# A change to a kernel

A Trainium2 kernel in Tile. Each change is traced through the code before it is run; then its result is given, and at the end why.

## The inputs

From the reference program:

~~~python
kernel_name = 'mk_prb_d2_jaxref_r4_28a8d3'
~~~

The reference program's inputs, by name, type and shape:

~~~text
L0_attn_hidden_states: float32 [4, 512, 512]
L0_attn_position_ids: int32 [4, 512]
L0_attn_q_w: float32 [512, 512]
L0_attn_k_w: float32 [512, 512]
L0_attn_v_w: float32 [512, 512]
L0_attn_o_w: float32 [512, 512]
L0_attn_W1: float32 [32, 16, 16]
L0_attn_b1: float32 [32, 1, 16]
L0_attn_ttt_norm_weight: float32 [32, 16]
L0_attn_ttt_norm_bias: float32 [32, 16]
L0_attn_ttt_lr_weight: float32 [32, 1, 512]
L0_attn_ttt_lr_bias: float32 [32, 1]
L0_attn_learnable_token_idx: float32 [16]
L0_attn_post_norm_weight: float32 [512]
L0_attn_post_norm_bias: float32 [512]
L0_ffn_gate_w: float32 [1408, 512]
L0_ffn_up_w: float32 [1408, 512]
L0_ffn_down_w: float32 [512, 1408]
L0_ffn_gate_s: float32 [1408]
L0_ffn_up_s: float32 [1408]
L0_ffn_down_s: float32 [512]
L1_attn_W_DKV: float32 [512, 128]
L1_attn_b_DKV: float32 [128]
L1_attn_W_UK: float32 [128, 2048]
L1_attn_b_UK: float32 [2048]
L1_attn_W_UV: float32 [128, 2048]
L1_attn_b_UV: float32 [2048]
L1_attn_W_DQ: float32 [512, 384]
L1_attn_b_DQ: float32 [384]
L1_attn_W_UQ: float32 [384, 2048]
L1_attn_b_UQ: float32 [2048]
L1_attn_W_QR: float32 [128, 64]
L1_attn_W_KR: float32 [128, 64]
L1_attn_W_O: float32 [2048, 512]
L1_attn_b_O: float32 [512]
L1_ffn_gate_up_proj: float32 [4, 512, 1024]
L1_ffn_down_proj: float32 [4, 512, 512]
~~~

## The kernel

This version passes the check below. Parts that the changes do not touch are left out, as marked.

~~~python
# ... lines 1 to 5 stand in the diff
from concourse import mybir
from concourse.masks import make_identity
from concourse._compat import with_exitstack
F32 = mybir.dt.float32
AF = mybir.ActivationFunctionType
ALU = mybir.AluOpType
AX = mybir.AxisListType
PSUM = bass.MemoryType.PSUM
P = 128
B, L, HS = 4, 512, 512
NT = B * L
NC = HS // P
NH, HD, K = 32, 16, 16
NM = L // K
NG = 16
W2 = NG * HD
CH = 4
CT = CH * K
NCHUNK = NM // CH
# ... lines 25 to 30 stand in the diff
NI = INTER // P
H, D, KVC, QC, RD = 16, 128, 128, 384, 64
HALF = RD // 2
THETA = 10000.0
NHG = 4
HPG = H // NHG
KQ = P - HALF
E, EI = 4, 512
@with_exitstack
def trunk_kernel(ctx: ExitStack, tc: tile.TileContext, a: dict, out: bass.AP):
    nc = tc.nc
    const = ctx.enter_context(tc.tile_pool(name="const", bufs=1))
    def load(pool, name, shape, src=None, eng=None):
# ... lines 44 to 82 stand in the diff
        ps_pj = px.enter_context(tc.tile_pool(name="b_pspj", bufs=2, space=PSUM))
        ps_ff = px.enter_context(tc.tile_pool(name="b_psff", bufs=2, space=PSUM))
        ps_dn = px.enter_context(tc.tile_pool(name="b_psdn", bufs=1, space=PSUM))
        ps_st = px.enter_context(tc.tile_pool(name="b_psst", bufs=1, space=PSUM))
        quarters = [slice(32 * q, 32 * q + 32) for q in range(4)]
        def mm(out, lhsT, rhs, start=True, stop=True):
# ... lines 89 to 230 stand in the diff
            tcols = slice(u * P, (u + 1) * P)
            def split(ap):
                return ap.rearrange("p (be al h d) -> p be al h d", be=NC, al=4, h=2)
            pk = psum()
            for be in range(NC):
                nc.tensor.transpose(pk[:, be * P : (be + 1) * P], k1[ch][:, be, tcols], ident)
            for h in range(2):
# ... lines 238 to 243 stand in the diff
            for h in range(2):
                nc.vector.tensor_add(
                    view[:, :, h, 64:128].rearrange("p be (al d) -> p be al d", d=HD),
# ... lines 247 to 252 stand in the diff
                    pl,
                    xTs[ch][:, c, tcols],
                    lrw[:, c, :].rearrange("p (al r) -> p r al", r=32)[:, :NS, :],
                    c == 0,
                    c == NC - 1,
                )
            nc.vector.tensor_add(t[:, :, 128:RW], pl, lrb_s)
            nc.scalar.activation(t[:, :, 128:RW], t[:, :, 128:RW], AF.Sigmoid)
            for b2 in range(2):
                for i in range(CH):
                    p0 = b2 * CT + i * K
# ... lines 264 to 269 stand in the diff
            ch, i = divmod(n, CH)
            kv = wk.tile([P, B, RW], F32, tag="kv", name=f"kv_{n}", bufs=3)
            nc.sync.dma_start(out=kv, in_=rows_d[ch][i].rearrange("s t b x -> (s t) b x"))
            def at(t, r):
                return t[r].rearrange("p be (b t) -> p b be t", b=B)[:, :, :, i * K : (i + 1) * K]
            sk = wk.tile([P, B, NC, 2, K], F32, tag="sk", name=f"sk_{n}")
            for h in range(2):
                nc.gpsimd.tensor_scalar_mul(sk[:, :, :, h, :], at(k1[ch], slice(0, P)), m2[:, h : h + 1])
            for al, r in enumerate(quarters):
                nc.gpsimd.tensor_copy(
                    wq_bd[r, :, al, HD:].rearrange("p (b be) t -> p b be t", b=B), at(q1[ch], r)
                )
            km = wk.tile([P, B, 4, 2, HD], F32, tag="km", name=f"km_{n}")
            for h in range(2):
                nc.gpsimd.tensor_scalar_mul(
# ... lines 285 to 289 left out
        def weights_out(n):
# ... lines 291 to 293 left out
            wh = wk.tile([P, NG, 2, HD], F32, tag="wh", name=f"wh_{n}")
# ... lines 295 to 297 left out
        def first_product(n, pre):
            pz = ps_st.tile([P, NG, 2 * HD], F32, tag="pz", name=f"pz_{n}")
# ... lines 300 to 310 left out
        def gradient(n, pz, pre):
# ... lines 312 to 327 left out
            def by_batch(ap):
                return ap.rearrange("p (b al) d -> p b (al d)", b=B)
# ... lines 330 to 343 left out
            nc.vector.scalar_tensor_tensor(u, xh, -1.0 / HD, u, ALU.mult, ALU.add)
            g = wk.tile([P, NG, HD], F32, tag="grad", name=f"grad_{n}")
            nc.vector.tensor_mul(g, u, spread(rl.rearrange("p b al -> p (b al)")))
            return g
        def update(n, g, pre):
            for be, r in enumerate(quarters):
                (nc.vector.tensor_copy if be < 2 else nc.scalar.copy)(g_bd[r, :, be, :], g[r])
            for b in range(B):
                for al, r in enumerate(quarters):
                    mm(
                        wacc[r, b].rearrange("p be d -> p (be d)"),
                        pre["km"][:, 4 * b + al, :],
                        g_bd[:, 4 * b + al].rearrange("p be d -> p (be d)"),
                        False,
                        True,
# ... lines 359 to 367 stand in the diff
            for be, r in enumerate(quarters):
                nc.vector.scalar_tensor_tensor(
                    a_bd[r, :, be, :K],
                    pz[r, :, HD:],
                    1.0,
                    mneg[r].unsqueeze(1).to_broadcast([32, NG, K]),
# ... lines 374 to 384 stand in the diff
                        a_bd[:, 4 * b + al],
                        False,
# ... lines 387 to 393 stand in the diff
            if i == CH - 1:
# ... lines 395 to 403 stand in the diff
                hid[ch] = wk.tile([P, NI, CW], F32, tag="hid", name=f"hid_{ch}", bufs=1)
            pf = ps_ff.tile([P, 2, CW], F32, tag="pf", name=f"pf_{ch}_{i}")
            for j, nm in enumerate(("wg", "wu")):
                w = wk.tile([P, NC, P], F32, tag=nm, name=f"{nm}_{ch}_{i}")
                nc.sync.dma_start(out=w, in_=a[nm][i])
                for c in range(NC):
                    mm(pf[:, j, :], w[:, c, :], xTs[ch][:, c, :], c == 0, c == NC - 1)
            sg = wk.tile([P, CW], F32, tag="sg", name=f"sg_{ch}_{i}")
            nc.scalar.activation(sg, pf[:, 0, :], AF.Silu, scale=gs[:, i : i + 1])
# ... lines 413 to 452 stand in the diff
                half = zb[:, 2 * j : 2 * j + 2].rearrange("p c t -> p (c t)")
                pv = psum()
                mm(pv, ones16, sq[:, 2 * j : 2 * j + 2].rearrange("p c t -> p (c t)"))
                rs = wk.tile([P, 512], F32, tag="pn_rs", name=f"pn_rs_{ch}_{j}", bufs=1)
                nc.scalar.activation(rs, pv, AF.Sqrt, bias=eps_ttt, scale=1.0)
                nc.vector.reciprocal(rs, rs)
                nc.vector.tensor_mul(half, half, rs)
            for be in range(NC):
                nc.scalar.activation(
# ... lines 462 to 472 stand in the diff
                for be in range(NC):
                    mm(pt[:, u : u + 1], sq[:, be, u * P : (u + 1) * P], onesd[:, :1], be == 0, be == NC - 1)
            nc.scalar.activation(rt, pt[:, :2], AF.Sqrt, bias=eps_ttt, scale=1.0)
            nc.vector.reciprocal(rt, rt)
            for u in range(2):
                po = psum()
                for be in range(NC):
                    mm(po, zb[:, be, u * P : (u + 1) * P], wo[:, be, :], be == 0, be == NC - 1)
                t = yf.pop((ch, u))
                nc.vector.scalar_tensor_tensor(t, po, rt[:, u : u + 1], t, ALU.mult, ALU.add)
                for b2 in range(2):
# ... lines 484 to 591 stand in the diff
                    nc.tensor.matmul(
                        po,
                        lhsT=inter[:, i, b * P : (b + 1) * P],
                        rhs=dn[:, i, :],
                        start=(i == 0),
                        stop=(i == EI // P - 1),
                    )
                nc.vector.tensor_add(y[b][:, e, :], po, y[b][:, e, :])
                nc.gpsimd.tensor_add(y[b][:, e, :], y[b][:, e, :], bo)
    with ExitStack() as px:
        one = px.enter_context(tc.tile_pool(name="e_one", bufs=1))
        wk = px.enter_context(tc.tile_pool(name="e_wk", bufs=2))
        ps_pj = px.enter_context(tc.tile_pool(name="e_pspj", bufs=3, space=PSUM))
        ps_sc = px.enter_context(tc.tile_pool(name="e_pssc", bufs=3, space=PSUM))
        ps_tr = px.enter_context(tc.tile_pool(name="e_pstr", bufs=2, space=PSUM))
        scale = 1.0 / math.sqrt(D)
# ... lines 608 to 613 left out
        def head_bias(name, wr):
            bias = load(one, name, [P, H])
            pb = ps_pj.tile([P, L], F32, tag="pj", name=f"pb_{name}")
# ... lines 617 to 623 left out
        for b in range(B):
            pt = ps_tr.tile([P, E, P], F32, tag="tr", name=f"lv_tr_{b}")
# ... lines 626 to 628 left out
        def turned(w, nm):
            pt = ps_tr.tile([P, HPG, P], F32, tag="tr", name=f"ptw_{nm}")
# ... lines 631 to 635 left out
        def group_weights(hg):
# ... lines 637 to 650 left out
            ow = wk.tile([P, HPG, HS], F32, tag="ow", name=f"ow_{hg}", bufs=1)
# ... lines 652 to 673 left out
        def queries_keys(hg, b, h, w):
            nm = f"{hg}_{b}_{h}"
# ... lines 676 to 691 left out
        def softmax(qT, kT, nm):
            pr = wk.tile([P, E, L], F32, tag="pr", name=f"prob_{nm}")
            for i in range(E):
                ps = ps_sc.tile([P, L], F32, tag="sc", name=f"sc_{nm}_{i}")
# ... lines 696 to 703 left out
        def context(pr, b, ctxT, h, nm):
            prT = wk.tile([P, E, L], F32, tag="prT", name=f"prT_{nm}")
            for i in range(E):
                pt = ps_tr.tile([P, E, P], F32, tag="tr", name=f"tr_{nm}_{i}")
# ... lines 708 to 716 left out
        def project_out(hg, b, w, ctxT):
            for e in range(E):
                po = ps_pj.tile([P, HS], F32, tag="pj", name=f"po_{hg}_{b}_{e}")
# ... lines 720 to 731 left out
        ws, cs, qk, probs = {}, {}, {}, {}
        ws[0] = group_weights(0)
        for i in range(len(units) + 2):
            if i < len(units):
                hg, b, h = units[i]
# ... lines 737 to 761 left out
        "tinv": np.tile((np.float32(1.0) / (i + 1).astype(np.float32))[None], (P, 1)),
# ... lines 763 to 767 left out
    hg, bp, h2 = np.meshgrid(np.arange(4), np.arange(2), np.arange(2), indexing="ij")
    head = hg.reshape(-1)[None, :] * 8 + q[:, None] * 2 + h2.reshape(-1)[None, :]
    w1 = inp["L0_attn_W1"][head, r16[:, None]].reshape(P, W2)
    b1 = inp["L0_attn_b1"][head, 0].reshape(P, W2)
    gamma = inp["L0_attn_ttt_norm_weight"][head].reshape(P, W2)
    beta = inp["L0_attn_ttt_norm_bias"][head].reshape(P, W2)
# ... lines 774 to 776 left out
    cols = (np.arange(H)[:, None] * D + perm[None, :]).reshape(-1)
# ... lines 778 to 834 left out
~~~

## The check

Each version is built for the chip and then run in the instruction-level simulator with its race detector on. The run must end, and the outputs must be finite and agree with the reference within bounds. A version can fail by a data race, a semaphore race, a deadlock, NaN or inf, wrong values, a read of memory that it has not written, or a refusal by the build. The simulator fills memory that was never written with NaN and refuses most reads of bytes that still belong to an earlier tile. Tile gives a tile its slot at its first write; tiles of one tag take their slots in the order in which the code first writes them, while other ready work may be reordered; a deadlock over slots is found when the kernel is built. The race detector takes semaphore waits and drains, with what follows from them, as order. Queue order serves between TensorE's matmuls and transposes, except in the row-tile case below; on another engine it does not order a compute instruction's write after an earlier compute instruction's read, whatever the distance. It also counts as data races, when nothing orders them, two engines on one PSUM bank and 32-partition quadrant, reads included; two matmuls from different row tiles of one tiling mode into one bank and quadrant; and two Pool instructions in which different Q7 cores both read or both write the same 16 partitions, the cores being counted from each operand's start partition. A wait on an engine's compute instruction covers its earlier compute instructions. Most reads of SBUF or PSUM bytes last written under another tensor's name are refused, padding included.

## Change 1, to the kernel above

~~~diff
--- before.py
+++ after.py
@@ -1,5 +1,6 @@
 import math
 from contextlib import ExitStack
+from itertools import chain
 import numpy as np
 import concourse.bass as bass
 import concourse.tile as tile
@@ -25,6 +26,8 @@
 CW = B * CT
 NS = 8
 RW = 2 * 64 + 4
+START = 17.0
+STEP_A, STEP_B, STEP_C = 11.0, 4.0, 8.0
 TTT_EPS = 1e-6
 LN_EPS = 1e-5
 INTER = 1408
@@ -44,39 +47,18 @@
         t = pool.tile(shape, F32, tag=name, name=name)
         (eng or nc.sync).dma_start(out=t, in_=a[name] if src is None else src)
         return t
-    def bcast_row(pool, name, n, src=None):
-        t = pool.tile([P, n], F32, tag=name, name=name)
-        row = a[name] if src is None else src
-        nc.gpsimd.dma_start(out=t, in_=row.unsqueeze(0).to_broadcast([P, n]))
-        return t
     ident = const.tile([P, P], F32, tag="ident", name="ident")
     make_identity(nc, ident)
     eps_ln = const.tile([P, 1], F32, tag="eps_ln", name="eps_ln")
     nc.vector.memset(eps_ln, LN_EPS)
     dram = ctx.enter_context(tc.tile_pool(name="dram", bufs=1, space=bass.MemoryType.DRAM))
     yd = dram.tile([B, L, HS], F32, tag="yd", name="yd")
+    xe_d = dram.tile([2 * NCHUNK, P, NC, E, 32], F32, tag="xe_d", name="xe_d")
+    bo = const.tile([P, HS], F32, tag="bo", name="bo")
     eps_ttt = const.tile([P, 1], F32, tag="eps_ttt", name="eps_ttt")
     nc.vector.memset(eps_ttt, TTT_EPS)
     def rows_of(ap, b):
         return ap[b].rearrange("(j e) d -> j e d", e=E)
-    def layernorm_T(src, wk, psp, b, put):
-        st = wk.tile([P, E, 6], F32, tag="ln_st", name=f"ln_st{b}")
-        mv = wk.tile([P, E, 2], F32, tag="ln_mv", name=f"ln_mv{b}")
-        for e in range(E):
-            nc.vector.bn_stats(out=st[:, e, :], in_=src[:, e, :])
-            nc.vector.bn_aggr(out=mv[:, e, :], in_=st[:, e, :])
-        rs = wk.tile([P, E], F32, tag="ln_rs", name=f"ln_rs{b}")
-        nc.scalar.activation(rs, mv[:, :, 1], AF.Sqrt, bias=eps_ln, scale=1.0)
-        nc.vector.reciprocal(rs, rs)
-        for e in range(E):
-            xn = wk.tile([P, HS], F32, tag="ln_xn", name=f"ln_xn{b}_{e}")
-            nc.vector.tensor_scalar(
-                xn, src[:, e, :], mv[:, e, 0:1], rs[:, e : e + 1], ALU.subtract, ALU.mult
-            )
-            pt = psp.tile([P, NC, P], F32, tag="ln_pt", name=f"ln_pt{b}_{e}")
-            for c in range(NC):
-                nc.tensor.transpose(pt[:, c, :], xn[:, c * P : (c + 1) * P], ident)
-            put(e, pt)
     with ExitStack() as px:
         one = px.enter_context(tc.tile_pool(name="b_one", bufs=1))
         wk = px.enter_context(tc.tile_pool(name="b_wk", bufs=2))
@@ -89,142 +71,108 @@
             nc.tensor.matmul(out, lhsT=lhsT, rhs=rhs, start=start, stop=stop, skip_group_check=True)
         def psum():
             return ps_pj.tile([P, 512], F32, tag="pj", name="pj")
-        def norm(ch):
-            xT = wk.tile([P, NC, CW], F32, tag="xT", name=f"xT{ch}", bufs=3)
-            for u in range(2):
-                xt = wk.tile([P, HS], F32, tag="xt", name=f"xt{ch}_{u}")
-                load_rows(xt, a["x"], ch, u)
-                st = wk.tile([P, 6], F32, tag="ln_st", name=f"ln_st{ch}_{u}")
-                mv = wk.tile([P, 2], F32, tag="ln_mv", name=f"ln_mv{ch}_{u}")
-                nc.vector.bn_stats(out=st, in_=xt)
-                nc.vector.bn_aggr(out=mv, in_=st)
-                rs = wk.tile([P, 1], F32, tag="ln_rs", name=f"ln_rs{ch}_{u}")
-                nc.scalar.activation(rs, mv[:, 1:2], AF.Sqrt, bias=eps_ln, scale=1.0)
-                nc.vector.reciprocal(rs, rs)
-                nc.vector.tensor_scalar(xt, xt, mv[:, 0:1], rs, ALU.subtract, ALU.mult)
-                pt = psum().rearrange("p (c t) -> p c t", c=NC)
-                for c in range(NC):
-                    nc.tensor.transpose(pt[:, c, :], xt[:, c * P : (c + 1) * P], ident)
-                nc.scalar.copy(xT[:, :, u * P : (u + 1) * P], pt)
-            return xT
+        xTs, xns = {}, {}
         def load_rows(t, src, ch, u):
             for b2 in range(2):
                 nc.sync.dma_start(
                     out=t[b2 * CT : (b2 + 1) * CT, :], in_=src[2 * u + b2, ch * CT : (ch + 1) * CT, :]
                 )
-        xTs = {0: norm(0)}
+        def row_norm(dst, src, nm):
+            st = wk.tile([P, 6], F32, tag="ln_st", name=f"ln_st{nm}")
+            mv = wk.tile([P, 2], F32, tag="ln_mv", name=f"ln_mv{nm}")
+            nc.vector.bn_stats(out=st, in_=src)
+            nc.vector.bn_aggr(out=mv, in_=st)
+            rs = wk.tile([P, 1], F32, tag="ln_rs", name=f"ln_rs{nm}")
+            nc.scalar.activation(rs, mv[:, 1:2], AF.Sqrt, bias=eps_ln, scale=1.0)
+            nc.vector.reciprocal(rs, rs)
+            nc.vector.tensor_scalar(dst, src, mv[:, 0:1], rs, ALU.subtract, ALU.mult)
+        def transposed(src):
+            pt = psum().rearrange("p (c t) -> p c t", c=NC)
+            for c in range(NC):
+                nc.tensor.transpose(pt[:, c, :], src[:, c * P : (c + 1) * P], ident)
+            return pt
+        def norm_rows(ch):
+            for u in range(2):
+                xt = wk.tile([P, HS], F32, tag="xt", name=f"xt{ch}_{u}", bufs=4)
+                load_rows(xt, a["x"], ch, u)
+                row_norm(xt, xt, f"{ch}_{u}")
+                xns[ch, u] = xt
+        def norm_turn(ch):
+            xTs[ch] = wk.tile([P, NC, CW], F32, tag="xT", name=f"xT{ch}", bufs=3)
+            for u in range(2):
+                nc.scalar.copy(xTs[ch][:, :, u * P : (u + 1) * P], transposed(xns.pop((ch, u))))
+                yield 0.6
+        norm_rows(0)
         wk_w = load(one, "wk", [P, NC, HS], a["wk"].rearrange("(c p) o -> p c o", p=P))
-        wv_w = load(one, "wv", [P, NC, HS], a["wv"].rearrange("(c p) o -> p c o", p=P), nc.scalar)
-        wq_w = load(one, "wq", [P, NC, HS], a["wq"].rearrange("(c p) o -> p c o", p=P))
-        lrw = load(one, "lrw", [P, NC, P], a["lrw"].rearrange("(c p) m -> p c m", p=P), nc.scalar)
-        lrb = bcast_row(one, "lrb", P, a["lrb"].rearrange("p o -> (p o)"))
-        m2 = load(one, "m2", [P, 2])
-        bones = load(one, "bones", [P, P])
-        cmask = load(one, "cmask", [P, 2, K])
-        tinv = load(one, "tinv", [P, K])
-        tok = bcast_row(one, "tok", K)
+        wv_w = load(one, "wv", [P, NC, HS], a["wv"].rearrange("(c p) o -> p c o", p=P))
         def by_head(name):
             return a[name].rearrange("(al r) (be bp h d) -> al r be bp h d", al=4, be=4, bp=2, h=2)[:, 0, :, 0]
-        def channel_row(name):
-            t = one.tile([P, NC, 4, 32], F32, tag=f"{name}_row", name=f"{name}_row")
-            for be in range(NC):
-                row = by_head(name)[:, be].rearrange("al h d -> al (h d)")
-                nc.gpsimd.dma_start(out=t[:, be], in_=row.unsqueeze(0).to_broadcast([P, 4, 32]))
-            return t.rearrange("p be al x -> p (be al x)")
-        def token_rows(name):
-            t = one.tile([P, 4, HD], F32, tag=f"{name}_tok", name=f"{name}_tok")
-            for be in range(NC):
-                for h in range(2):
-                    s = be * 2 + h
-                    nc.sync.dma_start(
-                        out=t[16 * s : 16 * s + 16], in_=by_head(name)[:, be, h].unsqueeze(0).to_broadcast([16, 4, HD])
-                    )
-            return t
-        def by_channel(name):
-            t = one.tile([P, NC], F32, tag=f"{name}_ch", name=f"{name}_ch")
-            for al in range(4):
-                nc.sync.dma_start(out=t[quarters[al], :], in_=by_head(name)[al].rearrange("be h d -> (h d) be"))
-            return t
-        gamma_row = channel_row("gamma")
-        gbeta_row = channel_row("beta")
-        g2 = token_rows("gamma")
-        b0 = token_rows("b1")
+        row = {nm: wk.tile([P, HS], F32, tag="yf", name=f"row_{nm}", bufs=4)[:1] for nm in ("gamma", "beta", "dsc", "small")}
+        rows_small = row["small"][:, : P + K]
+        for name in ("gamma", "beta"):
+            nc.scalar.dma_start(
+                out=row[name].rearrange("o (be al x) -> o be al x", be=NC, al=4),
+                in_=by_head(name).rearrange("al be h d -> be al (h d)").unsqueeze(0),
+            )
+        nc.scalar.dma_start(out=rows_small[:, :P], in_=a["lrb"].rearrange("p o -> o p"))
+        nc.scalar.dma_start(out=rows_small[:, P:], in_=a["tok"].unsqueeze(0))
+        bones = load(one, "bones", [P, P], eng=nc.scalar)
+        m2 = load(one, "m2", [P, 2], eng=nc.scalar)
+        gamma_row = wk.tile([P, HS], F32, tag="xr", name="gamma_row")
+        gbeta_row = one.tile([P, HS], F32, tag="gbeta_row", name="gbeta_row")
+        lrw = load(one, "lrw", [P, NC, P], a["lrw"].rearrange("(c p) m -> p c m", p=P))
+        wq_w = load(one, "wq", [P, NC, HS], a["wq"].rearrange("(c p) o -> p c o", p=P))
+        one_row = one.tile([1, P], F32, tag="one_row", name="one_row")
+        nc.vector.memset(one_row, 1.0)
+        def spread_row(dst, src):
+            pr = psum()[:, : src.shape[-1]]
+            mm(pr, one_row, src)
+            nc.vector.tensor_copy(dst, pr)
+        spread_row(gamma_row, row["gamma"])
+        spread_row(gbeta_row, row["beta"])
+        lrb = one.tile([P, P + K], F32, tag="lrb", name="lrb")
+        spread_row(lrb, rows_small)
+        tok = lrb[:, P:]
+        sel8 = one.tile([NS, P], F32, tag="sel8", name="sel8")
+        tok8 = one.tile([NS, 2, 4, HD], F32, tag="tok8", name="tok8")
+        for h in range(2):
+            r = slice(4 * h, 4 * h + 4)
+            nc.gpsimd.dma_start(
+                out=sel8[r], in_=a["bones"].rearrange("(be h r) p -> h be r p", be=4, h=2)[h, :, 0]
+            )
+            for j, name in enumerate(("gamma", "b1")):
+                nc.gpsimd.dma_start(out=tok8[r, j], in_=by_head(name)[:, :, h].rearrange("al be d -> be al d"))
         w0 = one.tile([P, NC, HD], F32, tag="w0", name="w0")
         for al in range(4):
             for h in range(2):
                 src = a["W1"].rearrange("p (be bp h d) -> p be bp h d", be=4, bp=2, h=2)
                 p0 = 32 * al + 16 * h
-                nc.scalar.dma_start(out=w0[p0 : p0 + 16], in_=src[32 * al : 32 * al + 16, :, 0, h, :])
+                nc.gpsimd.dma_start(out=w0[p0 : p0 + 16], in_=src[32 * al : 32 * al + 16, :, 0, h, :])
+        cmask = load(one, "cmask", [P, 2, K], eng=nc.gpsimd)
+        tinv = load(one, "tinv", [P, K], eng=nc.gpsimd)
+        by_tok = one.tile([P, 2, 4, HD], F32, tag="by_tok", name="by_tok")
         nc.vector.tensor_mul(gbeta_row, gbeta_row, gamma_row)
         nc.vector.tensor_sub(wv_w, wk_w, wv_w)
         nc.vector.tensor_mul(wv_w, wv_w, gamma_row.unsqueeze(1).to_broadcast([P, NC, HS]))
         lrb_s = one.tile([P, NS, 4], F32, tag="lrb_s", name="lrb_s")
-        nc.vector.tensor_copy(lrb_s, lrb.rearrange("p (al r) -> p r al", r=32)[:, :NS, :])
-        nc.vector.tensor_add(tok, tok, tinv)
-        nc.vector.tensor_scalar(tok, tok, 0.0, 1.0 / HD, ALU.max, ALU.mult)
-        ntok = one.tile([P, 1], F32, tag="ntok", name="ntok")
-        nc.vector.tensor_scalar_mul(ntok, tok[:, K - 1 : K], -1.0)
-        m2n = one.tile([P, 2], F32, tag="m2n", name="m2n")
-        nc.vector.tensor_scalar_mul(m2n, m2, ntok)
-        mneg = one.tile([P, K], F32, tag="mneg", name="mneg")
-        nc.vector.tensor_add(mneg, cmask[:, 0, :], cmask[:, 1, :])
-        nc.vector.tensor_mul(mneg, mneg, tok)
-        nc.vector.tensor_mul(g2, g2, g2)
-        def centre(t):
-            s = one.tile([P, 4], F32, tag="cen", name="cen")
-            nc.vector.tensor_reduce(s, t, AX.X, ALU.add)
-            nc.vector.scalar_tensor_tensor(
-                t, s.unsqueeze(2).to_broadcast([P, 4, HD]), -1.0 / HD, t, ALU.mult, ALU.add
-            )
-        centre(w0)
-        centre(b0)
-        wacc = ps_st.tile([P, B, NC, HD], F32, tag="wacc", name="wacc")
-        mm(wacc, ident, w0.unsqueeze(1).to_broadcast([P, B, NC, HD]))
-        gsum = one.tile([P, B, 4, HD], F32, tag="gsum", name="gsum")
-        nc.vector.tensor_scalar_mul(gsum, b0.unsqueeze(1).to_broadcast([P, B, 4, HD]), 1.0 / HD)
-        def zeroed(name, shape):
-            t = one.tile(shape, F32, tag=name, name=name)
-            nc.gpsimd.memset(t, 0.0)
-            return t
-        wq_bd = zeroed("wq_bd", [P, NG, 4, 2 * HD])
-        g_bd = zeroed("g_bd", [P, NG, 4, HD])
-        a_bd = zeroed("a_bd", [P, NG, 4, K + 1])
-        for be, r in enumerate(quarters):
-            nc.vector.tensor_copy(a_bd[r, :, be, K : K + 1], ntok[r].unsqueeze(1).to_broadcast([32, NG, 1]))
-        bias_o = one.tile([P, NG], F32, tag="bias_o", name="bias_o")
-        bsel = one.tile([P, 4], F32, tag="bsel", name="bsel")
-        nc.vector.tensor_add(
-            bsel,
-            bones.rearrange("p (be h t) -> p be h t", be=4, h=2)[:, :, 0, 0],
-            bones.rearrange("p (be h t) -> p be h t", be=4, h=2)[:, :, 1, 0],
-        )
-        b0h = one.tile([P, 4, 2, HD], F32, tag="b0h", name="b0h")
-        for h in range(2):
-            nc.vector.tensor_scalar(b0h[:, :, h, :], b0, m2[:, h : h + 1], 1.0 / HD, ALU.mult, ALU.mult)
-        pb = psum()
-        for b in range(B):
-            for al in range(4):
-                mm(
-                    pb[quarters[b], :NG].rearrange("p (be al) -> p be al", be=4)[:, :, al],
-                    b0h[:, al].rearrange("p h d -> p (h d)"),
-                    bsel,
-                )
-        nc.vector.tensor_copy(bias_o, pb[:, :NG])
+        nc.vector.tensor_copy(lrb_s, lrb[:, :P].rearrange("p (al r) -> p r al", r=32)[:, :NS, :])
+        for _ in norm_turn(0):
+            pass
         rows_d = [dram.tile([CH, NS, K, B, RW], F32, tag=f"rows{ch}", name=f"rows{ch}") for ch in range(NCHUNK)]
         z_d = [dram.tile([NC * P, B, CT], F32, tag=f"z{ch}", name=f"z{ch}") for ch in range(NCHUNK)]
         k1, q1, rows = {}, {}, {}
         def features(ch, w, got, tag, bufs):
-            t = wk.tile([P, NC, CW], F32, tag=tag, name=f"{tag}_{ch}", bufs=bufs)
+            t = got[ch] = wk.tile([P, NC, CW], F32, tag=tag, name=f"{tag}_{ch}", bufs=bufs)
             for be in range(NC):
                 pp = psum()[:, :CW]
                 for c in range(NC):
                     mm(pp, w[:, c, be * P : (be + 1) * P], xTs[ch][:, c, :], c == 0, c == NC - 1)
                 nc.scalar.copy(t[:, be, :], pp)
-            got[ch] = t
+                yield 1.72
         def keys(ch):
-            features(ch, wk_w, k1, "k1", 2)
+            return features(ch, wk_w, k1, "k1", 2)
         def queries(ch):
-            features(ch, wq_w, q1, "q1", 3)
+            return features(ch, wq_w, q1, "q1", 3)
         def token_tile(ch, u):
             t = wk.tile([P, NS, RW], F32, tag="rows", name=f"rows_{ch}_{u}")
             view = t.rearrange("p (be h) x -> p be h x", h=2)
@@ -238,6 +186,7 @@
                 nc.scalar.copy(
                     view[:, :, h, 0:64].rearrange("p be (al d) -> p be al d", d=HD), split(pk)[:, :, :, h, :]
                 )
+            yield 0.6
             pv = psum()
             for c in range(NC):
                 mm(pv, xTs[ch][:, c, tcols], wv_w[:, c, :], c == 0, c == NC - 1)
@@ -247,6 +196,7 @@
                     split(pv)[:, :, :, h, :],
                     split(gbeta_row)[:, :, :, h, :],
                 )
+            yield 3.43
             pl = psum()[:, : NS * 4].rearrange("p (s al) -> p s al", s=NS)
             for c in range(NC):
                 mm(
@@ -264,6 +214,7 @@
                     nc.sync.dma_start(
                         out=rows_d[ch][i, :, :, 2 * u + b2, :].rearrange("s t x -> t s x"), in_=t[p0 : p0 + K]
                     )
+            yield 1.0
         def spread(ap):
             return ap.unsqueeze(2).to_broadcast([P, NG, HD])
         def prepare(n):
@@ -359,9 +310,14 @@
                     )
             flat = gsum.rearrange("p b al d -> p (b al) d")
             nc.vector.scalar_tensor_tensor(flat, g, ntok, flat, ALU.mult, ALU.add)
-        zch = {}
-        def emit_out(n, g, pz, wh):
-            ch, i = divmod(n, CH)
+        zch, zbs = {}, {}
+        def queries_out(n, wh):
+            po = ps_st.tile([P, NC, 4, K + 1], F32, tag="pso", name=f"pso_{n}")
+            for b, r in enumerate(quarters):
+                for be in range(NC):
+                    mm(po[r, be, :, :K], wh[:, 4 * b + be, :], wq_bd[:, 4 * b + be, :, HD:], be == 0, False)
+            return po
+        def out_operands(n, g, pz):
             gh = wk.tile([P, NG, 2, HD], F32, tag="gh", name=f"gh_{n}")
             for h in range(2):
                 nc.gpsimd.tensor_scalar_mul(gh[:, :, h, :], g, m2[:, h : h + 1])
@@ -374,11 +330,11 @@
                     ALU.add,
                     ALU.mult,
                 )
-            po = ps_st.tile([P, NC, 4, K + 1], F32, tag="pso", name=f"pso_{n}")
-            for b, r in enumerate(quarters):
-                for be in range(NC):
-                    mm(po[r, be, :, :K], wh[:, 4 * b + be, :], wq_bd[:, 4 * b + be, :, HD:], be == 0, False)
-                for al in range(4):
+            return gh
+        def emit_out(n, po, gh):
+            ch, i = divmod(n, CH)
+            for al in range(4):
+                for b, r in enumerate(quarters):
                     mm(
                         po[r, :, al, :],
                         gh[:, 4 * b + al].rearrange("p h d -> p (h d)"),
@@ -387,7 +343,7 @@
                         True,
                     )
             if i == 0:
-                zch[ch] = wk.tile([P, NG, CT], F32, tag="zch", name=f"zch_{ch}")
+                zch[ch] = wk.tile([P, NG, CT], F32, tag="zch", name=f"zch_{ch}", bufs=1)
             flat = po.rearrange("p be al t -> p (be al) t")
             nc.vector.tensor_add(zch[ch][:, :, i * K : (i + 1) * K], flat[:, :, :K], spread(bias_o))
             nc.vector.tensor_add(bias_o, bias_o, flat[:, :, K])
@@ -395,9 +351,12 @@
                 dst = z_d[ch].rearrange("(x hd) b t -> hd x b t", hd=32)
                 for b, r in enumerate(quarters):
                     nc.sync.dma_start(out=dst[:, :, b, :], in_=zch[ch][r])
-        gs = load(one, "gs", [P, NI])
-        us = load(one, "us", [P, NI])
-        dsc = bcast_row(one, "dsc", HS)
+                zbs[ch] = wk.tile([P, NC, CW], F32, tag="zb", name=f"zb_{ch}", bufs=1)
+                nc.sync.dma_start(out=zbs[ch], in_=z_d[ch].rearrange("(be p) b t -> p be (b t)", p=P))
+        gs = load(one, "gs", [P, NI], eng=nc.gpsimd)
+        us = load(one, "us", [P, NI], eng=nc.gpsimd)
+        dsc = one.tile([P, HS], F32, tag="dsc", name="dsc")
+        nc.gpsimd.dma_start(out=row["dsc"], in_=a["dsc"].unsqueeze(0))
         hid, yf = {}, {}
         def gate_up(ch, i):
             if i == 0:
@@ -413,40 +372,79 @@
             nc.vector.scalar_tensor_tensor(
                 hid[ch][:, i, :], pf[:, 1, :], us[:, i : i + 1], sg, ALU.mult, ALU.mult
             )
+            yield 3.43
         def down(ch, u):
             xr = wk.tile([P, HS], F32, tag="xr", name=f"xr_{ch}_{u}")
             load_rows(xr, a["x"], ch, u)
             pd = ps_dn.tile([P, HS], F32, tag="pd", name=f"pd_{ch}_{u}")
             for i in range(NI):
-                w = wk.tile([P, HS], F32, tag="wd", name=f"wd_{ch}_{u}_{i}", bufs=3)
+                w = wk.tile([P, HS], F32, tag="wd", name=f"wd_{ch}_{u}_{i}", bufs=4)
                 nc.sync.dma_start(out=w, in_=a["wd"][i * P : (i + 1) * P, :])
                 mm(pd, hid[ch][:, i, u * P : (u + 1) * P], w, i == 0, i == NI - 1)
+                if i in (3, 7):
+                    yield 3.43
             t = wk.tile([P, HS], F32, tag="yf", name=f"yf_{ch}_{u}", bufs=4)
             nc.vector.tensor_mul(t, pd, dsc)
             nc.gpsimd.tensor_add(xr, xr, brow)
             nc.gpsimd.tensor_add(t, t, xr)
             yf[ch, u] = t
-        gamma_ch = by_channel("gamma")
-        beta_ch = by_channel("beta")
-        pnw = load(one, "pnw", [P, NC])
-        pnb = load(one, "pnb", [P, NC])
-        wo = load(one, "wo", [P, NC, HS], a["wo"].rearrange("(c p) o -> p c o", p=P))
+            yield 2.57
+        ch8 = one.tile([NS, 4, 32], F32, tag="ch8", name="ch8")
+        for j, name in enumerate(("gamma", "beta")):
+            nc.gpsimd.dma_start(
+                out=ch8[4 * j : 4 * j + 4], in_=by_head(name).rearrange("al be h d -> be al (h d)")
+            )
+        by_ch = one.tile([P, NS], F32, tag="by_ch", name="by_ch")
+        gamma_ch, beta_ch = by_ch[:, :NC], by_ch[:, NC:]
+        pnw = load(one, "pnw", [P, NC], eng=nc.gpsimd)
+        pnb = load(one, "pnb", [P, NC], eng=nc.gpsimd)
+        wo = one.tile([P, NC, HS], F32, tag="wo", name="wo")
         ones16 = one.tile([P, P], F32, tag="ones16", name="ones16")
         nc.vector.tensor_scalar_mul(ones16, bones, 1.0 / HD)
         onesd = one.tile([P, P], F32, tag="onesd", name="onesd")
         nc.vector.memset(onesd, 1.0 / HS)
-        pr = psum()
-        for c in range(NC):
-            pnb_b = wk.tile([P, P], F32, tag="pnb_b", name=f"pnb_b{c}")
-            nc.vector.tensor_copy(pnb_b, pnb[:, c : c + 1].to_broadcast([P, P]))
-            mm(pr, pnb_b, wo[:, c, :], c == 0, c == NC - 1)
         brow = one.tile([P, HS], F32, tag="brow", name="brow")
-        nc.vector.tensor_copy(brow, pr)
-        for c in range(NC):
-            nc.vector.tensor_scalar_mul(wo[:, c, :], wo[:, c, :], pnw[:, c : c + 1])
+        def finish_constants():
+            nc.sync.dma_start(out=wo, in_=a["wo"].rearrange("(c p) o -> p c o", p=P))
+            spread_row(dsc, row["dsc"])
+            pt = psum()[:, :NS]
+            nc.tensor.transpose(pt, ch8.rearrange("s al x -> s (al x)"), ident[:NS, :NS])
+            nc.vector.tensor_copy(by_ch, pt)
+            yield 1.0
+            pr = psum()
+            for c in range(NC):
+                pnb_b = wk.tile([P, P], F32, tag="pnb_b", name=f"pnb_b{c}")
+                nc.vector.tensor_copy(pnb_b, pnb[:, c : c + 1].to_broadcast([P, P]))
+                mm(pr, pnb_b, wo[:, c, :], c == 0, c == NC - 1)
+            nc.vector.tensor_copy(brow, pr)
+            for c in range(NC):
+                nc.vector.tensor_scalar_mul(wo[:, c, :], wo[:, c, :], pnw[:, c : c + 1])
+            yield 3.43
+        ones32 = one.tile([P, P], F32, tag="ones32", name="ones32")
+        nc.vector.memset(ones32, 1.0 / 32)
+        buv16 = one.tile([H, D], F32, tag="buv16", name="buv16")
+        nc.gpsimd.dma_start(out=buv16, in_=a["b_UV"].rearrange("(h d) -> h d", d=D))
+        buv_b = one.tile([P, H, 32], F32, tag="buv_b", name="buv_b")
+        nc.gpsimd.dma_start(out=bo, in_=a["b_O"].unsqueeze(0).to_broadcast([P, HS]))
+        def value_bias(hg):
+            if hg == 0:
+                pt = psum()[:, :H]
+                nc.tensor.transpose(pt, buv16, ident[:H, :H])
+                nc.vector.tensor_copy(buv_b, pt.unsqueeze(2).to_broadcast([P, H, 32]))
+            pb = psum()
+            for h, r in enumerate(quarters):
+                w = wk.tile([P, HS], F32, tag="wd", name=f"wob_{hg}_{h}", bufs=4)
+                nc.sync.dma_start(out=w, in_=a["W_O"][(4 * hg + h) * D : (4 * hg + h + 1) * D, :])
+                mm(pb[r], buv_b[:, 4 * hg + h, :], w)
+            part = wk.tile([P, HS], F32, tag="xt", name=f"bo_part{hg}", bufs=4)
+            nc.vector.tensor_copy(part, pb)
+            yield 1.3
+            pb = psum()
+            mm(pb, ones32, part)
+            nc.vector.tensor_add(bo, pb, bo)
+            yield 0.86
         def finish(ch):
-            zb = wk.tile([P, NC, CW], F32, tag="zb", name=f"zb_{ch}", bufs=1)
-            nc.sync.dma_start(out=zb, in_=z_d[ch].rearrange("(be p) b t -> p be (b t)", p=P))
+            zb = zbs.pop(ch)
             sq = wk.tile([P, NC, CW], F32, tag="pn_sq", name=f"pn_sq_{ch}", bufs=1)
             nc.scalar.activation(sq, zb, AF.Square)
             for j in range(2):
@@ -462,11 +460,13 @@
                     zb[:, be], zb[:, be], AF.Identity, bias=beta_ch[:, be : be + 1], scale=gamma_ch[:, be : be + 1]
                 )
             nc.gpsimd.tensor_add(zb, zb, q1[ch])
+            yield 1.72
             pm = psum()[:, :CW]
             for be in range(NC):
                 mm(pm, onesd, zb[:, be], be == 0, be == NC - 1)
             nc.vector.tensor_sub(zb, zb, pm.unsqueeze(1).to_broadcast([P, NC, CW]))
             nc.scalar.activation(sq, zb, AF.Square)
+            yield 1.72
             pt = psum()
             rt = wk.tile([P, 2], F32, tag="pn_rt", name=f"pn_rt_{ch}")
             for u in range(2):
@@ -484,108 +484,185 @@
                     nc.sync.dma_start(
                         out=yd[2 * u + b2, ch * CT : (ch + 1) * CT, :], in_=t[b2 * CT : (b2 + 1) * CT, :]
                     )
-        keys(0)
-        queries(0)
-        for u in range(2):
-            token_tile(0, u)
+                xt = wk.tile([P, HS], F32, tag="xt", name=f"x1_{ch}_{u}", bufs=4)
+                row_norm(xt, t, f"1_{ch}_{u}")
+                xns[ch, u] = xt
+                yield 4.4
+            for u in range(2):
+                xs = wk.tile([P, NC, E, 32], F32, tag="xs", name=f"xs_{ch}_{u}")
+                nc.scalar.copy(xs, transposed(xns.pop((ch, u))).rearrange("p c (j e) -> p c e j", e=E))
+                nc.sync.dma_start(out=xe_d[2 * ch + u], in_=xs)
+                yield 0.6
+        def between(ch):
+            fin = finish(ch - 1) if ch > 0 else iter(())
+            for i in range(NI):
+                yield from gate_up(ch, i)
+                if i == NI - 3:
+                    yield from take(fin, 1)
+            if ch == 0:
+                yield from finish_constants()
+            nxt = iter(())
+            if ch + 1 < NCHUNK:
+                nxt = chain(
+                    norm_turn(ch + 1), keys(ch + 1), token_tile(ch + 1, 0), token_tile(ch + 1, 1), queries(ch + 1)
+                )
+            extra = value_bias(ch - 1) if 1 <= ch <= NHG else iter(())
+            for u in range(2):
+                dn = down(ch, u)
+                for j in range(3):
+                    yield from take(nxt, 2)
+                    yield from take(dn, 1)
+                    yield from take(fin, 1)
+            yield from extra
+            yield from nxt
+            yield from fin
+            if ch + 2 < NCHUNK:
+                norm_rows(ch + 2)
+        def take(it, k):
+            for _ in range(k):
+                v = next(it, None)
+                if v is not None:
+                    yield v
+        work = chain(*(between(ch) for ch in range(NCHUNK)))
+        due = 0.0
+        def fill(us):
+            nonlocal due
+            due += us
+            while due > 0 and (v := next(work, None)) is not None:
+                due -= v
+        norm_rows(1)
+        for _ in chain(keys(0), token_tile(0, 0), token_tile(0, 1), queries(0)):
+            pass
+        nc.vector.tensor_add(tok, tok, tinv)
+        nc.vector.tensor_scalar(tok, tok, 0.0, 1.0 / HD, ALU.max, ALU.mult)
+        ntok = one.tile([P, 1], F32, tag="ntok", name="ntok")
+        nc.vector.tensor_scalar_mul(ntok, tok[:, K - 1 : K], -1.0)
+        m2n = one.tile([P, 2], F32, tag="m2n", name="m2n")
+        nc.vector.tensor_scalar_mul(m2n, m2, ntok)
+        mneg = one.tile([P, K], F32, tag="mneg", name="mneg")
+        nc.vector.tensor_add(mneg, cmask[:, 0, :], cmask[:, 1, :])
+        nc.vector.tensor_mul(mneg, mneg, tok)
+        pt = psum()[:, :P]
+        mm(pt, sel8, tok8.rearrange("s j al d -> s (j al d)"))
+        nc.vector.tensor_copy(by_tok.rearrange("p j al d -> p (j al d)"), pt)
+        g2, b0 = by_tok[:, 0], by_tok[:, 1]
+        nc.vector.tensor_mul(g2, g2, g2)
+        def centre(t):
+            s = one.tile([P, 4], F32, tag="cen", name="cen")
+            nc.vector.tensor_reduce(s, t, AX.X, ALU.add)
+            nc.vector.scalar_tensor_tensor(
+                t, s.unsqueeze(2).to_broadcast([P, 4, HD]), -1.0 / HD, t, ALU.mult, ALU.add
+            )
+        centre(w0)
+        centre(b0)
+        wacc = ps_st.tile([P, B, NC, HD], F32, tag="wacc", name="wacc")
+        mm(wacc, ident, w0.unsqueeze(1).to_broadcast([P, B, NC, HD]))
+        gsum = one.tile([P, B, 4, HD], F32, tag="gsum", name="gsum")
+        nc.vector.tensor_scalar_mul(gsum, b0.unsqueeze(1).to_broadcast([P, B, 4, HD]), 1.0 / HD)
+        def zeroed(name, shape):
+            t = one.tile(shape, F32, tag=name, name=name)
+            nc.gpsimd.memset(t, 0.0)
+            return t
+        wq_bd = zeroed("wq_bd", [P, NG, 4, 2 * HD])
+        g_bd = zeroed("g_bd", [P, NG, 4, HD])
+        a_bd = zeroed("a_bd", [P, NG, 4, K + 1])
+        for be, r in enumerate(quarters):
+            nc.vector.tensor_copy(a_bd[r, :, be, K : K + 1], ntok[r].unsqueeze(1).to_broadcast([32, NG, 1]))
+        bias_o = one.tile([P, NG], F32, tag="bias_o", name="bias_o")
+        bsel = one.tile([P, 4], F32, tag="bsel", name="bsel")
+        nc.vector.tensor_add(
+            bsel,
+            bones.rearrange("p (be h t) -> p be h t", be=4, h=2)[:, :, 0, 0],
+            bones.rearrange("p (be h t) -> p be h t", be=4, h=2)[:, :, 1, 0],
+        )
+        b0h = one.tile([P, 4, 2, HD], F32, tag="b0h", name="b0h")
+        for h in range(2):
+            nc.vector.tensor_scalar(b0h[:, :, h, :], b0, m2[:, h : h + 1], 1.0 / HD, ALU.mult, ALU.mult)
+        pb = psum()
+        for b in range(B):
+            for al in range(4):
+                mm(
+                    pb[quarters[b], :NG].rearrange("p (be al) -> p be al", be=4)[:, :, al],
+                    b0h[:, al].rearrange("p h d -> p (h d)"),
+                    bsel,
+                )
+        nc.vector.tensor_copy(bias_o, pb[:, :NG])
+        fill(START)
         pre = prepare(0)
         for n in range(NM):
-            ch, i = divmod(n, CH)
             wh = weights_out(n)
             pz = first_product(n, pre)
+            po = queries_out(n, wh)
             g = gradient(n, pz, pre)
+            gh = out_operands(n, g, pz)
+            fill(STEP_A)
             update(n, g, pre)
-            emit_out(n, g, pz, wh)
-            more = ch + 1 < NCHUNK
-            if i == 0:
-                if more:
-                    xTs[ch + 1] = norm(ch + 1)
-                for j in range(6):
-                    gate_up(ch, j)
-            elif i == 1:
-                if more:
-                    keys(ch + 1)
-                for j in range(6, NI):
-                    gate_up(ch, j)
-            elif i == 2:
-                if more:
-                    for u in range(2):
-                        token_tile(ch + 1, u)
-                    queries(ch + 1)
-                down(ch, 0)
-            else:
-                if ch > 0:
-                    finish(ch - 1)
-                down(ch, 1)
+            fill(STEP_B)
+            emit_out(n, po, gh)
+            fill(STEP_C)
             if n + 1 < NM:
                 pre = prepare(n + 1)
-        finish(NCHUNK - 1)
-    ypool = ctx.enter_context(tc.tile_pool(name="ypool", bufs=1))
+        for _ in chain(work, finish(NCHUNK - 1)):
+            pass
+    ypool = ctx.enter_context(tc.tile_pool(name="ypool", bufs=1, reuse_waits="tile"))
     y = [ypool.tile([P, E, HS], F32, tag=f"y{b}", name=f"y{b}") for b in range(B)]
-    for b in range(B):
-        nc.sync.dma_start(out=y[b], in_=rows_of(yd, b))
-    lat = ctx.enter_context(tc.tile_pool(name="lat", bufs=1))
+    lat = ctx.enter_context(tc.tile_pool(name="lat", bufs=1, reuse_waits="tile"))
     ckv = lat.tile([P, B, L], F32, tag="ckv", name="ckv")
     cq = lat.tile([P, QC // P, B, L], F32, tag="cq", name="cq")
-    with tc.tile_pool(name="d_one", bufs=1) as one, tc.tile_pool(
-        name="d_wk", bufs=2
+    with tc.tile_pool(name="d_one", bufs=1, reuse_waits="tile") as one, tc.tile_pool(
+        name="d_wk", bufs=2, reuse_waits="tile"
     ) as wk, tc.tile_pool(name="d_ps", bufs=2, space=PSUM) as psp:
-        wdkv = load(one, "W_DKV", [P, NC, KVC], a["W_DKV"].rearrange("(c p) o -> p c o", p=P))
-        wdq = load(one, "W_DQ", [P, NC, QC], a["W_DQ"].rearrange("(c p) o -> p c o", p=P))
-        bdkv = load(one, "b_DKV", [P, 1])
-        bdq = load(one, "b_DQ", [P, QC // P])
-        bo = bcast_row(one, "b_O", HS)
-        xe = one.tile([P, NC, E, B, P], F32, tag="xe", name="xe")
-        buv = load(one, "b_UV", [P, H], a["b_UV"].rearrange("(h p) -> p h", p=P))
-        buv_b = one.tile([P, H, P], F32, tag="buv_b", name="buv_b")
-        nc.vector.tensor_copy(buv_b, buv.unsqueeze(2).to_broadcast([P, H, P]))
-        pbo = psp.tile([P, HS], F32, tag="po", name="pbo")
-        for h in range(H):
-            ow = wk.tile([P, HS], F32, tag="ow_h", name=f"ow_{h}")
-            nc.scalar.dma_start(out=ow, in_=a["W_O"][h * D : (h + 1) * D, :])
-            nc.tensor.matmul(pbo, lhsT=buv_b[:, h, :], rhs=ow, start=(h == 0), stop=(h == H - 1))
-        nc.vector.tensor_add(bo, pbo, bo)
+        xe = one.tile([P, 2 * NCHUNK, NC, E, 32], F32, tag="xe", name="xe")
+        for k in range(2 * NCHUNK):
+            nc.sync.dma_start(out=xe[:, k], in_=xe_d[k])
+        wdkv = load(one, "W_DKV", [P, NC, KVC], a["W_DKV"].rearrange("(c p) o -> p c o", p=P), nc.gpsimd)
+        wdq = load(one, "W_DQ", [P, NC, QC], a["W_DQ"].rearrange("(c p) o -> p c o", p=P), nc.gpsimd)
+        bdkv = load(one, "b_DKV", [P, 1], eng=nc.gpsimd)
+        bdq = load(one, "b_DQ", [P, QC // P], eng=nc.gpsimd)
         def weights(e):
             gu = wk.tile([P, NC, 2 * EI], F32, tag="gu", name=f"gu_{e}")
             nc.sync.dma_start(out=gu, in_=a["gu"][e].rearrange("(c p) o -> p c o", p=P))
             dn = wk.tile([P, EI // P, HS], F32, tag="dn", name=f"dn_{e}")
             nc.scalar.dma_start(out=dn, in_=a["dn"][e].rearrange("(c p) o -> p c o", p=P))
             return gu, dn
+        def product(e, ps, w, col):
+            for c in range(NC):
+                nc.tensor.matmul(
+                    ps, lhsT=w[:, c, col : col + P], rhs=xe[:, :, c, e, :], start=(c == 0), stop=(c == NC - 1)
+                )
+        def by_chunk(ap):
+            return ap.rearrange("p (k b j) -> p k b j", k=NCHUNK, b=B)
+        def by_batch(ap):
+            return ap.rearrange("p b (k j) -> p k b j", k=NCHUNK)
+        ws = {0: weights(0)}
         for b in range(B):
-            def put(e, pt, b=b):
-                nc.scalar.copy(xe[:, :, e, b, :], pt)
-            layernorm_T(y[b], wk, psp, b, put)
+            nc.sync.dma_start(out=y[b], in_=rows_of(yd, b))
         for e in range(E):
-            gu, dn = weights(e)
-            def product(ps, w, col):
-                for c in range(NC):
-                    nc.tensor.matmul(
-                        ps,
-                        lhsT=w[:, c, col : col + P],
-                        rhs=xe[:, c, e].rearrange("p b j -> p (b j)"),
-                        start=(c == 0),
-                        stop=(c == NC - 1),
-                    )
             for m in range(1 + QC // P):
-                pl = psp.tile([P, B * P], F32, tag="ln_pt", name=f"lat_{e}_{m}")
-                src = pl.rearrange("p (b j) -> p b j", b=B)
+                pl = psp.tile([P, B * P], F32, tag="pl", name=f"lat_{e}_{m}")
+                cols = slice(e * P, (e + 1) * P)
                 if m == 0:
-                    product(pl, wdkv, 0)
-                    nc.vector.tensor_scalar_add(ckv[:, :, e * P : (e + 1) * P], src, bdkv)
+                    product(e, pl, wdkv, 0)
+                    dst, bias = ckv[:, :, cols], bdkv
                 else:
-                    product(pl, wdq, (m - 1) * P)
-                    nc.vector.tensor_scalar_add(
-                        cq[:, m - 1, :, e * P : (e + 1) * P], src, bdq[:, m - 1 : m]
-                    )
+                    product(e, pl, wdq, (m - 1) * P)
+                    dst, bias = cq[:, m - 1, :, cols], bdq[:, m - 1 : m]
+                nc.vector.tensor_scalar_add(by_batch(dst), by_chunk(pl), bias)
+        for e in range(E):
+            gu, dn = ws.pop(e)
+            if e + 1 < E:
+                ws[e + 1] = weights(e + 1)
             inter = wk.tile([P, EI // P, B * P], F32, tag="inter", name=f"inter_{e}")
             for i in range(EI // P):
                 pg = psp.tile([P, B * P], F32, tag="pg", name=f"epg_{e}_{i}")
-                product(pg, gu, i * P)
+                product(e, pg, gu, i * P)
                 pu = psp.tile([P, B * P], F32, tag="pu", name=f"epu_{e}_{i}")
-                product(pu, gu, EI + i * P)
+                product(e, pu, gu, EI + i * P)
                 sg = wk.tile([P, B * P], F32, tag="sg", name=f"esg_{e}_{i}")
                 nc.scalar.activation(sg, pg, AF.Silu)
-                nc.vector.tensor_mul(inter[:, i, :], pu, sg)
+                nc.vector.tensor_mul(
+                    by_batch(inter[:, i].rearrange("p (b j) -> p b j", b=B)), by_chunk(pu), by_chunk(sg)
+                )
             for b in range(B):
                 po = psp.tile([P, HS], F32, tag="po", name=f"epo_{e}_{b}")
                 for i in range(EI // P):
~~~

### Trace

1. The diff in order.
- Imports and constants: `chain`; `START = 17.0`, `STEP_A, STEP_B, STEP_C = 11.0, 4.0, 8.0`.
- Const pool: `bcast_row` and `layernorm_T` go; DRAM `xe_d` and SBUF `bo` appear.
- Norm: split into `norm_rows` (tag `xt`, 4 slots) and the generator `norm_turn` (tag `xT`).
- Weights and rows: four one-partition rows on tag `yf`; `gamma_row` on tag `xr`; `spread_row` through a `pj` bank; `sel8`/`tok8`/`by_tok`.
- Generators: `features`, `token_tile`, `gate_up`, `down` and `finish` now yield costs. `features` sets `got[ch]` at tile creation, before any write.
- Output: `queries_out`, `out_operands` and `emit_out` split; `zch` gets one slot; `zb` is loaded in `emit_out`.
- Late constants: `finish_constants`, `value_bias` (tags `wd`, `xt`).
- Scheduling: `between`, `take`, `fill`; the main loop spends 11, 4 and 8 per step.
- Expert phase: `xe` is loaded from `xe_d`, with new orderings `by_chunk` and `by_batch`.

2. Rows on tag `yf`. Could `row["dsc"]` be overwritten before use? The first writes run gamma, beta, small, dsc and fill four slots. `spread_row(dsc, row["dsc"])` sits in `finish_constants`, which `between(0)` runs before any `down(0, u)`, so `yf_0_0` comes later in the code and takes another slot first. `row["small"]` is written on columns `:P` and `P:P+K`, exactly what is read. `gamma_row` on `xr` has its last read in the `wv_w` multiply, ahead of any `xr_0_0`. No fault.

3. One-row products. `mm(pr, one_row, src)` has lhsT [1,128] and rhs [1,n], n at most 512, out [128,n]: one bank, legal. `by_tok` comes from `sel8` [8,128] and `tok8` [8,128]; both row halves (h=0 and h=1) are filled by DMA before the product. The transposes of `ch8` and `buv16` use `ident[:8,:8]` and `ident[:16,:16]`, matching their partition counts.

4. `pso`. `queries_out` starts each quadrant at `be == 0` with `start=True`; on trn2 the Trainium skill's PSUM page says this clears the bank's bits in the written quadrant only. Column K is first written in `emit_out` with `start=False`: bits are clear, so it overwrites, once per `al`. The loop swap to `al` outside `b` leaves each quadrant's first writer unchanged. It holds.

5. Pacing is the new kind of ordering: the code order of a chunk's features now depends on arithmetic. Does work for chunk ch+1 always precede `prepare(4(ch+1))`, and does `emit_out` always set `zbs[ch-1]` before `finish(ch-1)` starts? Costs per generator:
- `gate_up`: NI = 1408/128 = 11, so 11 × 3.43 = 37.73.
- `norm_turn`: 2 × 0.6 = 1.2. `keys`, `queries`: 4 × 1.72 = 6.88 each. `token_tile`: 0.6 + 3.43 + 1.0 = 5.03, twice 10.06. Sum of `nxt`: 25.02.
- `down`: 3.43 + 3.43 + 2.57 = 9.43, twice 18.86.
- `finish`: 1.72 × 2 + 4.4 × 2 + 0.6 × 2 = 13.44.
- `finish_constants`: 4.43, chunk 0 only. `value_bias`: 2.16, chunks 1 to 4.

Hence `between(0)` = 37.73 + 4.43 + 25.02 + 18.86 = 86.04; chunks 1 to 4 are 97.21 each; chunks 5 and 6 are 95.05 each.

6. `fill` carries `due`, so after n full steps the total budget is 17 + 23n, and an item is pulled only when the cost already consumed is below the budget.

Early side: `finish(0)` starts at 86.04 + 9 × 3.43 = 116.91. `emit_out(3)` is traced at budget 17 + 69 + 15 = 101, before that. For chunk 7, `finish(6)` starts at 664.98 + 30.87 = 695.85, against 653 when `emit_out(27)` is traced. No missing key.

7. Late side: cumulative end of `between(ch)` against the budget at `prepare(4(ch+1))`:
- ch 0: 86.04 against 109.
- ch 1: 183.25 against 201.
- ch 2: 280.46 against 293.
- ch 3: 377.67 against 385.
- ch 4: 474.88 against 477.
- ch 5: 569.93 against 569. The last item starts at 568.21, below 569, so it is pulled; complete.
- ch 6: 664.98 against 17 + 28 × 23 = 661. Short.

8. Which items are missing at 661? In `between(6)`, the six `take(nxt, 2)` calls use 12 items: 2 norm, 4 keys, 3 + 3 token. `fin` has 6 items and up to 7 takes, so it is exhausted; `extra` is empty for ch 6. The last four items are `queries(7)`, starting at 658.10, 659.82, 661.54 and 663.26. Items `be` = 0 and 1 are pulled; after the second, consumed is 661.54 and `due` is -0.54, so `fill(STEP_C)` of n = 27 stops. `be` = 2 and 3 of `q1[7]` have no code before `pre = prepare(28)`.

9. Does `prepare(28)` read those bytes? `divmod(28, 4)` gives ch 7, i 0. The line `at(q1[ch], r)` reads `t[r].rearrange("p be (b t) -> p b be t", b=B)`, that is all four `be`, in each quarter. No KeyError stops it, since `t = got[ch] = wk.tile(...)` registered the tile at the first item. Could Tile order the later copies first? Dependencies come from traced order, so a write traced after the read becomes a write-after-read, which puts the copies after it.

10. What is in those bytes? Tag `q1` has 3 slots; `q1_7` takes the slot of `q1_4`, whose last reader `finish(4)` ran in `between(5)`. `be` 2 and 3 therefore hold bytes last written under `q1_4`. Reading them under `q1_7` is a read of data belonging to another tile, refused on every schedule.

11. Remaining places. `xt`: `norm_rows(2)` follows the turn of chunk 1, and `x1` and `bo_part` follow older turns, so four slots suffice. `value_bias` sums four 32-partition quadrants with `ones32` = 1/32, giving the head sum once. `xe` columns run (ch, u, b2, j), which is `(k b j)` with b = 2u + b2; `by_batch` matches. PSUM tags: pj 2, pf 2, pd 1, wacc, pz, pso: 8 banks. The lines left out of `gradient` and `prepare` do not alter the printed `q1` read.

12. Weighing: nothing earlier in the build or run is seen to fail. The pacing falls short once, at chunk 7, where `prepare(28)` reads half of `q1_7` before it is written. This does not depend on scheduling. The forecast is a refused read of memory that still holds another tile's data, with wrong values only if that check let it through.

Verdict before the run: it reads memory that it has not written, or goes out of bounds (chance of passing: 4 in 100).

### Result

The version read memory that it had not written, or went out of bounds.

~~~text
RuntimeError: Attempt to read data for sbuf tensor q1_7_7403 (id: 1122) accessed memory that's potentially conflicting with
  - q1_4_4331 (line 165, id: 669)
~~~

## Trying a fix

Steps 7 to 10 found this fault. The message's read tensor `q1_7_7403` is the `q1_7` that `prepare(28)` reads with `be` 2 and 3 untraced; `q1_4_4331`, with line 165 and id 669, owned the slot. Readiness must be forced before `prepare`, whatever the pacing costs.

~~~diff
--- before.py
+++ after.py
@@ -162,4 +162,5 @@
         z_d = [dram.tile([NC * P, B, CT], F32, tag=f"z{ch}", name=f"z{ch}") for ch in range(NCHUNK)]
         k1, q1, rows = {}, {}, {}
+        written = set()
         def features(ch, w, got, tag, bufs):
             t = got[ch] = wk.tile([P, NC, CW], F32, tag=tag, name=f"{tag}_{ch}", bufs=bufs)
@@ -169,4 +170,5 @@
                     mm(pp, w[:, c, be * P : (be + 1) * P], xTs[ch][:, c, :], c == 0, c == NC - 1)
                 nc.scalar.copy(t[:, be, :], pp)
+                written.add((tag, ch, be))
                 yield 1.72
         def keys(ch):
@@ -602,4 +604,6 @@
             fill(STEP_C)
             if n + 1 < NM:
+                while ("q1", (n + 1) // CH, NC - 1) not in written:
+                    due -= next(work)
                 pre = prepare(n + 1)
         for _ in chain(work, finish(NCHUNK - 1)):
~~~

Before `prepare(28)` the loop pulls the two missing items, so all of `q1_7` is written first; `queries` comes last in `nxt`, so keys and token rows are covered too. The cost stays in `due`, and `finish(6)` still starts after `emit_out(27)`. The last `zb_6` read precedes `emit_out(31)`. No tile or slot is added. The remaining risk is a fault in the last chunk or the expert phase that this stop hid. Chance of passing: 84 in 100.

The patched version passed the check.

The run confirms that tracing the `be` 2 and 3 copies before `prepare(28)` removes the refusal, and that no further fault shows in the last chunk or the expert phase; the patched version was not run on a chip. The patch cures the fault. By the printed costs the loop pulls two items, only at chunk 7; the pacing there gives way, and `due` carries the cost. The other boundaries stay as they were.

## Why change 1 failed

The rule comes from the check: most reads under one tile's name of bytes last written under another are refused, as the read here was. A tile that is registered is not thereby written, and Tile takes dependencies from the traced order. Before the change `queries(ch + 1)` ran whole at `i == 2`, so every block was traced before the next chunk's `prepare`.

A chip would be harmed too (not run): by the code order the late copies follow the read, so step 28 would use chunk 4's queries for half its channels.

The trace in hindsight. Steps 5 to 10 decided it, and they hold: recounting gives the same cumulative costs, budgets, item starts and item count. Step 11 set aside left-out lines of `gradient` and `prepare`; the deciding read itself is printed. The result settles the doubt in step 9 whether Tile could move the late copies ahead of the read: it did not. The patched version passed, so no second fault was hidden behind this one.

To carry over. Where a change deals work out by a cost budget, sum the costs to each consumer at every chunk, the last included, and check that the writes of all the bytes that the read covers are traced before the read; that the tile is registered is not enough.
